# A change to a kernel

A Trainium2 kernel in Tile. Each change is traced through the code before it is run; then its result is given, and at the end why.

## The inputs

From the reference program:

~~~python
kernel_name = 'mk_seq_preln_d2_jaxref_r8_545c63'
~~~

The reference program's inputs, by name, type and shape:

~~~text
L0_attn_h_t: float32 [2, 1024, 128]
L0_attn_W_DQ: float32 [128, 32]
L0_attn_b_DQ: float32 [32]
L0_attn_W_UQ: float32 [32, 1024]
L0_attn_b_UQ: float32 [1024]
L0_attn_W_DKV: float32 [128, 32]
L0_attn_b_DKV: float32 [32]
L0_attn_W_UK: float32 [32, 1024]
L0_attn_b_UK: float32 [1024]
L0_attn_W_UV: float32 [32, 1024]
L0_attn_b_UV: float32 [1024]
L0_attn_W_QR: float32 [32, 256]
L0_attn_b_QR: float32 [256]
L0_attn_W_KR: float32 [128, 32]
L0_attn_b_KR: float32 [32]
L0_attn_W_O: float32 [1024, 128]
L0_attn_b_O: float32 [128]
L0_ffn_gate_w: float32 [8, 128]
L0_ffn_expert_gate: float32 [8, 352, 128]
L0_ffn_expert_up: float32 [8, 352, 128]
L0_ffn_expert_down: float32 [8, 128, 352]
L0_ffn_shared_gate: float32 [352, 128]
L0_ffn_shared_up: float32 [352, 128]
L0_ffn_shared_down: float32 [128, 352]
L1_attn_w_qkv: float32 [128, 384]
L1_attn_w_out: float32 [128, 128]
L1_ffn_Wr: float32 [128, 8]
L1_ffn_br: float32 [8]
L1_ffn_W1: float32 [8, 128, 128]
L1_ffn_b1: float32 [8, 128]
L1_ffn_W2: float32 [8, 128, 128]
L1_ffn_b2: float32 [8, 128]
~~~

## The kernel

This version passes the check below. Parts that the changes do not touch are left out, as marked.

~~~python
import math
from contextlib import ExitStack
from itertools import chain, islice, zip_longest
import ml_dtypes
import numpy as np
import concourse.bass as bass
import concourse.tile as tile
from concourse import mybir
from concourse.masks import make_identity
from concourse._compat import with_exitstack
F32 = mybir.dt.float32
BF16 = mybir.dt.bfloat16
I32 = mybir.dt.int32
AF = mybir.ActivationFunctionType
ALU = mybir.AluOpType
AX = mybir.AxisListType
PSUM = bass.MemoryType.PSUM
P = 128
B, S, D = 2, 1024, 128
NT = S // P
NTT = B * NT
NE = 8
LN_EPS = 1e-5
H0, DC, DR = 8, 32, 32
DA = DC + 1
QSCALE = 1.0 / math.sqrt(128 + DR)
FF = 352
FCH = ((0, 128), (128, 128), (256, 96))
WE = 2 * FF + 3 * D
NBLK = (2 * S + NE * (P - 1)) // P
H1, DH, NG = 16, 8, 4
SCALE1 = DH ** -0.5
MASKED = -(2.0 ** 100)
IN_ORDER = {mybir.EngineType.PE, mybir.EngineType.DVE, mybir.EngineType.Pool}
IN_ORDER.add(mybir.EngineType.SP)
ALL_IN_ORDER = IN_ORDER | {mybir.EngineType.Activation}
XB = 12
KP = 9 * DH
@with_exitstack
def two_layers(ctx: ExitStack, tc: tile.TileContext, a: dict, out: bass.AP):
    nc = tc.nc
    const = ctx.enter_context(tc.tile_pool(name="const", bufs=1))
    xt_pool = ctx.enter_context(tc.tile_pool(name="xt", bufs=2))
    small = ctx.enter_context(tc.tile_pool(name="small", bufs=3))
    ffn = ExitStack()
    w_ffn = ffn.enter_context(tc.tile_pool(name="w_ffn", bufs=1, side="right"))
    rt = ffn.enter_context(tc.tile_pool(name="rt", bufs=1, side="right"))
    x = const.tile([P, NTT, D], F32, name="x")
# ... lines 49 to 53 left out
    ident = const.tile([P, P], F32, name="ident")
    make_identity(nc, ident)
    identb = const.tile([P, P], BF16, name="identb")
    make_identity(nc, identb)
    mask_st = const.tile([P, P], BF16, name="mask_st")
# ... lines 59 to 63 left out
    mask_ts = const.tile([P, P], BF16, name="mask_ts")
# ... lines 65 to 69 left out
    mhalf = const.tile([P, NT], F32, name="mhalf")
    nc.gpsimd.memset(mhalf, -0.5)
    rev_i = const.tile([P, NE], I32, name="rev_i")
    nc.gpsimd.iota(rev_i, pattern=[[-1, NE]], base=NE, channel_multiplier=0)
    rev = const.tile([P, NE], F32, name="rev")
    nc.vector.tensor_copy(rev, rev_i)
    end_i = const.tile([P, 1], I32, name="end_i")
    nc.gpsimd.iota(end_i, pattern=[[0, 1]], base=NE * P, channel_multiplier=1)
    row_end = const.tile([P, 1], F32, name="row_end")
    nc.vector.tensor_copy(row_end, end_i)
    def load(name, shape, src):
        t = const.tile(shape, F32, name=name)
        nc.scalar.dma_start(t, src)
        return t
# ... lines 84 to 88 left out
    def layernorm_steps(b, bank, xt, keep=None, halves=(0, 1), fine=False, pool=False):
        stats = small.tile([P, NT, 6], F32, name="stats")
        mv = small.tile([P, NT, 2], F32, name="mv")
        rows = [4 * half + i for half in halves for i in range(4)]
# ... lines 93 to 97 left out
        rstd = small.tile([P, len(rows)], F32, name="rstd")
        inverse = rsqrt_pool if pool else rsqrt_steps
        for _ in inverse(mv[:, rows[0] : rows[-1] + 1, 1], rstd, len(rows)):
# ... lines 101 to 103 left out
        for m, n in enumerate(rows):
            if keep is None:
                xn = small.tile([P, D], F32, name="xn", bufs=4)
# ... lines 107 to 124 left out
    def rsqrt_steps(v, rstd, n):
        var = small.tile([P, n], F32, name="var")
        nc.vector.tensor_scalar(var, v, LN_EPS, None, ALU.add)
        half = small.tile([P, n], I32, name="vhalf")
# ... lines 129 to 132 left out
        fix = small.tile([P, n], F32, name="fix")
        for _ in range(4):
# ... lines 135 to 138 left out
    def rsqrt_pool(v, rstd, n):
        var = small.tile([P, n], F32, name="var")
        nc.gpsimd.tensor_scalar(var, v, LN_EPS, None, ALU.add)
        nc.gpsimd.tensor_tensor(rstd, var, mhalf[:, 0:n], ALU.pow)
        fix = small.tile([P, n], F32, name="fix")
        nc.gpsimd.tensor_tensor(fix, rstd, rstd, ALU.mult)
        nc.gpsimd.tensor_tensor(fix, fix, var, ALU.mult)
        nc.gpsimd.tensor_scalar(fix, fix, -0.5, 1.5, ALU.mult, ALU.add)
        nc.gpsimd.tensor_tensor(rstd, rstd, fix, ALU.mult)
        for _ in range(2):
            yield
    def spread(steps, n):
        for _ in steps:
            for _ in range(n):
                yield
    def top2_steps(s, n, low, found):
        for k in range(2):
            top = small.tile([P, n], F32, name=f"top{k}")
            nc.vector.tensor_reduce(top, s, AX.X, ALU.max)
            hot = small.tile([P, n, NE], F32, name=f"hot{k}")
            nc.vector.tensor_tensor(
                hot, s, top.unsqueeze(2).to_broadcast([P, n, NE]), ALU.is_equal
            )
            nc.vector.tensor_mul(hot, hot, rev.unsqueeze(1).to_broadcast([P, n, NE]))
            at = small.tile([P, n], F32, name=f"at{k}")
            nc.vector.tensor_reduce(at, hot, AX.X, ALU.max)
            nc.vector.tensor_tensor(
                hot, hot, at.unsqueeze(2).to_broadcast([P, n, NE]), ALU.is_equal
            )
            found.append((top, hot, at))
            if k == 0:
                yield
                rest = small.tile([P, n, NE], F32, name="rest")
                nc.vector.scalar_tensor_tensor(rest, hot, low, s, ALU.mult, ALU.add)
                s = rest
    def top2(s, n, low):
        found = []
        for _ in top2_steps(s, n, low, found):
            pass
        return found
    def after(n, steps, every=1):
        for _ in range(n):
            yield
        yield from spread(steps, every)
    def hurry(steps, n):
        for k, _ in enumerate(steps):
            if k % n == n - 1:
                yield
    def once(f, *args):
        f(*args)
        yield
    def beside(main, extras, ends=False):
        for _ in main:
            extras = [e for e in extras if next(e, e) is not e]
        while ends and extras:
            extras = [e for e in extras if next(e, e) is not e]
        return extras
    wall = w_ffn.tile([P, NE + 1, WE], F32, name="wall")
    xn_d = [tc.dram_tile([S, D], F32, name=f"xn{b}") for b in range(B)]
    ys_d = [tc.dram_tile([NBLK * P, D], F32, name=f"ys{b}") for b in range(B)]
    quot = ExitStack()
    u_pool = quot.enter_context(tc.tile_pool(name="u", bufs=2))
    w_vo = u_pool.tile([P, 2, D], F32, name="w_vo", bufs=1)
    late = []
    tri = rt.tile([P, P], BF16, name="tri")
# ... lines 204 to 208 left out
    onesq = rt.tile([P, P], BF16, name="onesq")
    nc.vector.memset(onesq, 1.0)
    before = rt.tile([P, NE, NE], F32, name="before")
# ... lines 212 to 216 left out
    def counted(name, shape, pattern, by_partition=0):
        t = rt.tile(shape, F32, name=name)
        i = rt.tile([P, P], I32, name="counted")
        n = 1
        for k in shape[1:]:
            n *= k
        nc.gpsimd.iota(i[:, 0:n], pattern=pattern, base=0, channel_multiplier=by_partition)
        nc.vector.tensor_copy(t if len(shape) == 2 else t.rearrange("p a b -> p (a b)"), i[:, 0:n])
        return t
    thr = counted("thr", [P, NE, NT], [[0, NE], [P, NT]])
    nth = counted("nth", [P, NBLK], [[1, NBLK]])
    col = counted("col", [P, P], [[1, P]])
    ids = counted("ids", [P, 2, NT], [[0, 2], [P, NT]], 1)
    PAD = 4
    cums = [rt.tile([P, PAD + NT, NE], BF16, name=f"cum{i}") for i in range(4)]
# ... lines 232 to 234 left out
    def route(b, bank, spare):
        xn = spare().rearrange("p (n d) -> p n d", d=D)
        xt = xt_pool.tile([P, S], F32, name="xt")
        yield from layernorm_steps(b, bank, xt, xn, fine=True, pool=True)
        nc.sync.dma_start(xn_d[b].rearrange("(n p) d -> p n d", p=P), xn)
        yield
# ... lines 241 to 246 left out
        top = small.tile([P, NT], F32, name="lmax")
        nc.vector.tensor_reduce(top, lg, AX.X, ALU.max)
        pr = rt.tile([P, NT, NE], F32, name="probs", bufs=2)
        bc = [P, NT, NE]
        nc.vector.tensor_tensor(pr, lg, top.unsqueeze(2).to_broadcast(bc), ALU.subtract)
        yield
        nc.scalar.activation(pr, pr, AF.Exp)
        yield
        tot = small.tile([P, NT], F32, name="tot")
        nc.vector.tensor_reduce(tot, pr, AX.X, ALU.add)
        nc.vector.reciprocal(tot, tot)
        nc.vector.tensor_mul(pr, pr, tot.unsqueeze(2).to_broadcast(bc))
        yield
        found = []
        for _ in top2_steps(pr, NT, -2.0, found):
            yield
        (v1, hot1, _), (v2, hot2, _) = found
        yield
        h0 = cums[0]
        nc.vector.tensor_tensor(h0[:, PAD:], hot1, hot2, ALU.add)
        for i in range(3):
            m = 1 << i
            nc.vector.tensor_tensor(
                cums[i + 1][:, PAD:], cums[i][:, PAD:], cums[i][:, PAD - m : PAD + NT - m], ALU.add
            )
        yield
        yield
        rk = bank()[:, 0 : (NT + 1) * NE].rearrange("p (n e) -> p n e", e=NE)
        nc.tensor.matmul(rk[:, 0:NT], tri, h0[:, PAD:], start=True, stop=False)
        nc.tensor.matmul(
            rk[:, 0:NT], onesq, cums[3][:, PAD - 1 : PAD + NT - 1], start=False, stop=True
        )
        nc.tensor.matmul(rk[:, NT], onesq, cums[3][:, PAD + NT - 1], start=True, stop=True)
# ... lines 280 to 282 left out
        t8 = rt.tile([P, NE, NT], F32, name="t8", bufs=2)
        nc.vector.tensor_tensor(
            t8, rk[:, NT].unsqueeze(2).to_broadcast([P, NE, NT]), thr, ALU.is_gt
        )
        nb = rt.tile([P, NE], F32, name="nblk", bufs=2)
        nc.vector.tensor_reduce(nb, t8, AX.X, ALU.add)
        nc.vector.tensor_tensor(
            t8, nb.unsqueeze(1).to_broadcast(sq), before, ALU.mult
        )
        yield
        first = rt.tile([P, NE], F32, name="fblk", bufs=2)
        nc.vector.tensor_reduce(first, t8, AX.X, ALU.add)
        at = rt.tile([P, NT, NE], F32, name="place", bufs=2)
        nc.vector.tensor_scalar(first, first, float(P), None, ALU.mult)
        nc.vector.tensor_tensor(
            at, rk[:, 0:NT], first.unsqueeze(1).to_broadcast(bc), ALU.add
        )
        yield
        pf = rt.tile([P, 2, NT], F32, name="posf", bufs=2)
        for k, hot in enumerate((hot1, hot2)):
            nc.vector.tensor_mul(hot, hot, at)
            nc.vector.tensor_reduce(pf[:, k, :], hot, AX.X, ALU.add)
        pos = const.tile([P, 2, NT], I32, name=f"pos{b}")
# ... lines 306 to 308 left out
        nc.vector.tensor_scalar(tot, tot, 1e-20, None, ALU.add)
        nc.vector.reciprocal(tot, tot)
        v = rt.tile([P, 2, NT], F32, name="v", bufs=2)
        for k, vk in enumerate((v1, v2)):
            nc.vector.tensor_mul(v[:, k, :], vk, tot)
        yield
        partf = []
        for k, (by, op) in enumerate(((P - 1, ALU.bitwise_and), (7, ALU.logical_shift_right))):
            ti = rt.tile([P, 2, NT], I32, name=f"part{k}")
            nc.vector.tensor_scalar(ti, pos, by, None, op)
            tf = rt.tile([P, 2, NT], F32, name=f"partf{k}")
# ... lines 320 to 322 left out
        rb = rt.tile([P, 2 * NT, 2, NBLK], F32, name="rb")
        def flat2(t):
            return t.rearrange("p k n -> p (k n)")
        nc.vector.tensor_tensor(
            rb[:, :, 0, :], nth.unsqueeze(1).to_broadcast(bc),
            flat2(partf[1]).unsqueeze(2).to_broadcast(bc), ALU.is_equal,
        )
        yield
        nc.vector.tensor_tensor(
            rb[:, :, 1, :], rb[:, :, 0, :], flat2(v).unsqueeze(2).to_broadcast(bc), ALU.mult
        )
        yield
        nc.vector.tensor_tensor(
            rb[:, :, 0, :], rb[:, :, 0, :], flat2(ids).unsqueeze(2).to_broadcast(bc), ALU.mult
        )
        of = rt.tile([P, 2, NBLK], F32, name="of", bufs=2)
        def one_hot(k):
            oh = spare().rearrange("p (n d) -> p n d", d=P)
            nc.vector.tensor_tensor(
                oh, col.unsqueeze(1).to_broadcast([P, NT, P]),
                partf[0][:, k, :].unsqueeze(2).to_broadcast([P, NT, P]), ALU.is_equal,
            )
            return oh
        yield
        ohs = [one_hot(0)]
# ... lines 348 to 350 left out
        for k in range(2):
# ... lines 352 to 359 left out
            if k == 0:
                nc.vector.tensor_copy(o2, pi)
            else:
                nc.vector.tensor_tensor(o2, o2, pi, ALU.add)
        row = rt.tile([P, NBLK], I32, name=f"row{b}")
        nc.vector.tensor_copy(row, of[:, 0, :])
        yield
        nc.vector.tensor_scalar(first, first, 1.0 / P, None, ALU.mult)
        nc.vector.tensor_tensor(first, first, nb, ALU.add)
        bc = [P, NBLK, NE]
        gone = rt.tile(bc, F32, name="gone")
        nc.vector.tensor_tensor(
            gone, nth.unsqueeze(2).to_broadcast(bc), first.unsqueeze(1).to_broadcast(bc), ALU.is_ge
        )
        ef = rt.tile([P, NBLK], F32, name="ef", bufs=2)
        nc.vector.tensor_reduce(ef, gone, AX.X, ALU.add)
        nc.vector.tensor_scalar(ef, ef, float(NE - 1), float(WE), ALU.min, ALU.mult)
        base = rt.tile([P, NBLK], I32, name=f"base{b}")
        nc.vector.tensor_scalar(base, ef, float(WE), None, ALU.add)
        routed[b] = xt, pos, base, row, of[:, 1, :]
        yield
    xb_pool = ffn.enter_context(tc.tile_pool(name="xb", bufs=XB, side="right"))
    xbs, turns = {}, set()
    def get(b):
        row = routed[b][3]
        for j in range(NBLK):
            while j >= XB and (b, (j - XB) // 4) not in turns:
                yield
            xb = xb_pool.tile([P, D], F32, name="xb")
# ... lines 389 to 395 left out
    with ExitStack() as att:
        ps = att.enter_context(tc.tile_pool(name="ps", bufs=3, space=PSUM))
        pn = att.enter_context(tc.tile_pool(name="pn", bufs=1, space=PSUM))
        pu = att.enter_context(tc.tile_pool(name="pu", bufs=1, space=PSUM))
        wa = att.enter_context(tc.tile_pool(name="wa", bufs=1))
        lat = att.enter_context(tc.tile_pool(name="lat", bufs=2))
        q_pool = att.enter_context(tc.tile_pool(name="q", bufs=6))
        e0_pool = att.enter_context(tc.tile_pool(name="e0", bufs=10))
        s_pool = att.enter_context(tc.tile_pool(name="s", bufs=4))
        def bank0():
            return ps.tile([P, 512], F32, tag="ps", name="bank0")
        def spare0():
            t = e0_pool.tile([P, 2, 512], F32, tag="ex0", name="spare")
            return t.rearrange("p a b -> p (a b)")
        quot_bank = [lambda: pn.tile([P, 512], F32, tag="pn", name="y")]
        w_up = q_pool.tile([P, 3, H0, DA], F32, tag="q2", name="w_up")
        nc.scalar.dma_start(w_up, a["w_up"])
        w_o = q_pool.tile([P, H0, D], F32, tag="q2", name="w_o")
        nc.scalar.dma_start(w_o, a["w_o"].rearrange("(h d) e -> d h e", d=P))
        g = wa.tile([DA, H0, DC + DR], F32, name="g")
# ... lines 416 to 427 left out
        gc = wa.tile([DA, H0], F32, name="gc")
        gp = ps.tile([P, H0, DA], F32, tag="ps", name="gp")
# ... lines 430 to 435 left out
        vo = ps.tile([P, 2, D], F32, tag="ps", name="vo")
# ... lines 437 to 444 left out
        bv = q_pool.tile([P, H0, P], F32, tag="q2", name="bv")
        nc.vector.tensor_copy(bv, w_up[:, 2, :, DC : DC + 1].to_broadcast([P, H0, P]))
        bo = ps.tile([P, D], F32, tag="ps", name="bo")
# ... lines 448 to 451 left out
        b_all = wa.tile([P, D], F32, name="b_all")
        nc.vector.tensor_tensor(b_all, bo, b_o, ALU.add)
        onesb = wa.tile([P, P], BF16, name="onesb")
        nc.vector.memset(onesb, 1.0)
        ones32 = wa.tile([P, DC], F32, name="ones32")
        nc.vector.memset(ones32, 1.0)
        mps = [wa.tile([P, 4, 4, 64], BF16, name=f"mp{i}") for i in range(2)]
        for t in mps:
            nc.gpsimd.memset(t, 0.0)
        mrs = [wa.tile([P, 2, S], BF16, name=f"mr{i}") for i in range(2)]
        ctx_b, qs, last_rows = {}, {}, {}
        def prepare(b):
            xt = xt_pool.tile([P, S], F32, name="xt")
            xn = e0_pool.tile([P, NT, D], F32, tag="ex0", name="xn0")
            yield from layernorm_steps(b, bank0, xt, xn)
            cq = lat.tile([DA, S], F32, name="cq")
            nc.gpsimd.memset(cq[DC:DA, :], 1.0)
            key2 = lat.tile([P, S], F32, name="key2")
            pq = ps.tile([P, S], F32, tag="ps", name="pcq")
            pk = ps.tile([P, S], F32, tag="ps", name="pk")
# ... lines 472 to 484 left out
            val = lat.tile([P, NT, DC], F32, name="val")
            pv = ps.tile([P, NT, DC], F32, tag="ps", name="pv")
# ... lines 487 to 494 left out
            cc = lat.tile([P, H0, NT], F32, name="cc")
            pc = ps.tile([P, NT, H0], F32, tag="ps", name="pc")
# ... lines 497 to 507 left out
        def queries(i):
# ... lines 509 to 511 left out
            for pr in range(2):
                pq = ps.tile([P, S], F32, tag="ps", name="pq")
# ... lines 514 to 519 left out
                q2 = q_pool.tile([P, S], F32, tag="q2", name="q2")
# ... lines 521 to 523 left out
        def maxima0(i):
            b, hg = divmod(i, 2)
            _, key2, _, cc = ctx_b[b]
            mx2 = small.tile([P, 4, NT, 2], F32, name="mx2a", bufs=2)
            rows = None
            for st in range(NT):
                for c in range(2):
                    for pr in range(2):
                        sc = ps.tile([P, 2, 512], F32, tag="ps", name="sc")
# ... lines 533 to 546 left out
                if st % 4 == 3:
                    half = st // 4
                    sts = slice(4 * half, 4 * half + 4)
                    m4 = small.tile([P, 4, 4], F32, name="m4", bufs=2)
# ... lines 551 to 557 left out
                    for k in range(3):
                        nc.vector.tensor_copy(mp[:, :, :, k], m4)
                        if k < 2:
                            r = small.tile([P, 4, 4], F32, name=f"mq{k}", bufs=2)
                            nc.vector.tensor_tensor(r, m4, mp[:, :, :, k], ALU.subtract)
                            m4 = r
                    def rows(half=half, mp=mp):
                        pm = ps.tile([P, 2, 512], F32, tag="ps", name="pm")
                        for j in range(4):
                            for n in range(4):
                                nc.tensor.matmul(
                                    pm[
                                        64 * (j % 2) : 64 * (j % 2) + 64, j // 2,
                                        n * P : (n + 1) * P,
                                    ],
                                    mp[:, j, n, :], identb, start=True, stop=True,
                                )
                        nc.scalar.copy(mrs[i % 2][:, :, 512 * half : 512 * half + 512], pm)
            last_rows[i] = rows
        def attend0(i):
# ... lines 578 to 580 left out
            def run():
                if late:
                    late.pop(0)()
            adder = nc.vector if i == 2 * B - 1 else nc.gpsimd
            for c in range(2):
# ... lines 586 to 588 left out
                for k in range(NT):
                    es = []
                    for pr in range(2):
                        sc = ps.tile([P, 2, 512], F32, tag="ps", name="sc")
# ... lines 593 to 604 left out
                        ex = e0_pool.tile([P, 2, 512], F32, name="ex0")
                        nc.scalar.activation(ex, sc, AF.Exp)
                        es.append(ex)
                        if k == 1:
                            t = s_pool.tile([P, 2, 512], F32, name="sum")
# ... lines 610 to 619 left out
                    if ud is None:
                        ud = pu.tile([P, 512], F32, tag="pu", name="ud")
                    def values(k=k, es=es, ud=ud):
                        for j in range(4):
                            nc.tensor.matmul(
                                ud[DC * j : DC * (j + 1), :], val[:, k, :],
                                es[j // 2][:, j % 2, :], start=(k == 0), stop=(k == NT - 1),
                            )
# ... lines 628 to 631 left out
                def end(c=c, ud=ud, sums=sums, es=es, values=values):
                    values()
                    us = u_pool.tile([P, 2, 512], F32, name="us", bufs=1)
                    nc.scalar.copy(us[:, 0, :], ud)
                    den = pn.tile([P, 512], F32, tag="pn", name="den")
# ... lines 637 to 643 left out
                    ot = u_pool.tile([P, 512], F32, name="ot0", bufs=1)
                    def divide(n):
                        cs = slice(n * P, (n + 1) * P)
                        rden = u_pool.tile([P, P], F32, name="rden")
                        nc.vector.reciprocal(rden, us[:, 1, cs])
                        nc.vector.tensor_tensor(ot[:, cs], us[:, 0, cs], rden, ALU.mult)
                    def add():
                        y = quot_bank[0]().rearrange("p (n d) -> p n d", d=D)
                        for n in range(4):
                            nc.tensor.matmul(
                                y[:, n, :], ot[:, n * P : (n + 1) * P], w_vo[:, hg, :],
                                start=True, stop=True,
                            )
                        n0 = b * NT + 4 * c
                        nc.vector.tensor_add(
                            x[:, n0 : n0 + 4, :], y, x[:, n0 : n0 + 4, :]
                        )
# ... lines 661 to 667 left out
        for _ in prepare(0):
            pass
        for _ in queries(0):
# ... lines 671 to 680 left out
            def more():
                if i == 1:
                    yield from prepare(1)
                if i + 1 < n:
                    yield from queries(i + 1)
# ... lines 686 to 694 left out
    ma = ctx.enter_context(tc.tile_pool(name="ma", bufs=2, space=PSUM, reuse_waits="tile"))
    sa = ctx.enter_context(tc.tile_pool(name="sa", bufs=3, space=PSUM, reuse_waits="tile"))
    pu1 = ctx.enter_context(tc.tile_pool(name="pu1", bufs=1, space=PSUM, reuse_waits="tile"))
    def banks():
        return ma.tile([P, 2, 512], F32, tag="ma", name="banks")
    def bank1():
        return sa.tile([P, 512], F32, tag="sa", name="bank1")
    hid = ffn.enter_context(tc.tile_pool(name="hid", bufs=2, side="right", reuse_waits="tile"))
    sgp = ffn.enter_context(tc.tile_pool(name="sg", bufs=2, side="right", reuse_waits="tile"))
    blk = ffn.enter_context(tc.tile_pool(name="blk", bufs=2, side="right", reuse_waits="tile"))
    hds = [blk.tile([P, 3 * D], F32, name=f"hds{i}", bufs=1) for i in range(3)]
    for t in hds:
        nc.gpsimd.memset(t[:, FF:], 0.0)
    def shared(b):
        xt = routed[b][0]
        for gi in range(2):
            cols = slice(512 * gi, 512 * (gi + 1))
            n0 = b * NT + 4 * gi
            hd = hid.tile([P, 3, 512], F32, name="hd")
            for c, (f0, fn) in enumerate(FCH):
                gu = ma.tile([P, 2, 512], F32, tag="ma", name="gu")
# ... lines 716 to 720 left out
                sl = sgp.tile([P, 512], F32, name="sl")
# ... lines 722 to 724 left out
            yield
            acc = bank1().rearrange("p (n d) -> p n d", d=D)
            for i in range(4):
                for c, (f0, fn) in enumerate(FCH):
                    c0 = 2 * FF + D * c
                    nc.tensor.matmul(
# ... lines 731 to 735 left out
    def blocks(b):
        _, _, base, row, weight = routed[b]
# ... lines 738 to 740 left out
        def turn(gi):
            j, m = groups[gi]
            tp = bank1()
            for i in range(m):
                nc.tensor.transpose(tp[:, i * P : (i + 1) * P], xbs[b, j + i], ident)
            xbt = blk.tile([P, 4 * P], F32, name="xbt")
            nc.scalar.copy(xbt[:, : m * P], tp[:, : m * P])
            xbts[gi] = xbt
            turns.add((b, gi))
        def up(j):
# ... lines 751 to 756 left out
            gu = ma.tile([P, 2, 512], F32, tag="ma", name="gub")
# ... lines 758 to 762 left out
            sl = sgp.tile([P, FF], F32, name="slb")
# ... lines 764 to 766 left out
        def mid(j):
            ht = bank1()[:, 0 : 3 * P].rearrange("p (c n) -> p c n", n=P)
            for c in range(3):
                nc.tensor.transpose(
                    ht[:, c, :], hds[j % 3][:, c * P : (c + 1) * P], ident
                )
            h = blk.tile([P, 3, P], F32, name="hts")
            nc.scalar.copy(h, ht)
            hts[j] = h
        ybs = {}
        def down(j):
            gi = j // 4
            if gi not in ybs:
                ybs[gi] = blk.tile([P, 4, D], F32, name="yb")
            y = pu1.tile([P, D], F32, tag="pu1", name="yblk")
            for c, (f0, fn) in enumerate(FCH):
                nc.tensor.matmul(
                    y, hts[j][:fn, c, :],
# ... lines 785 to 787 left out
            nc.vector.tensor_scalar(
                ybs[gi][:, j % 4, :], y, weight[:, j : j + 1], None, ALU.mult
            )
            j0, m = groups[gi]
# ... lines 792 to 794 left out
        for j in range(NBLK + 2):
# ... lines 796 to 803 left out
            yield
    def combine(b, half):
        pos = routed[b][1]
        for k in range(2):
            for n in range(4 * half, 4 * half + 4):
                nc.gpsimd.indirect_dma_start(
                    out=x[:, b * NT + n, :], out_offset=None, in_=ys_d[b],
                    in_offset=bass.IndirectOffsetOnAxis(ap=pos[:, k, n : n + 1], axis=0),
                    bounds_check=NBLK * P - 1, oob_is_err=True, compute_op=ALU.add,
                )
                yield
    def quotients():
        quot_bank[0] = bank1
        while late:
            late.pop(0)()
            if len(late) % 2 == 0:
                yield
    def spare1():
        return hid.tile([P, 3, 512], F32, tag="hd", name="spare")[:, 0:2].rearrange("p a b -> p (a b)")
    def experts():
        yield from blocks(0)
        passed.append("blocks")
        yield from shared(0)
        passed.append("shared")
        yield from shared(1)
        yield from blocks(1)
    passed = []
    def rows1():
        yield from hurry(route(1, bank1, spare1), 3)
        rows = get(1)
        while "blocks" not in passed:
            next(rows, None)
            yield
        for _ in range(2):
            next(rows, None)
            yield
        for half in range(2):
            for n, _ in enumerate(combine(0, half)):
                if n % 2:
                    next(rows, None)
                yield
            passed.append(half)
        yield from rows
    main = experts()
    extras = [ahead, quotients(), after(3, rows1())]
    with tc.manual_schedule(engines=ALL_IN_ORDER):
        extras = beside(islice(main, 8), extras)
    quot.close()
    early = ctx.enter_context(tc.tile_pool(name="early", bufs=1, reuse_waits="tile"))
    rope = ctx.enter_context(tc.tile_pool(name="rope", bufs=2, reuse_waits="tile"))
    qkp = [
        [early.tile([P, 4, S], BF16, name=f"{n}p{i}") for n in ("q", "k")] for i in range(3)
    ]
    WH, HV = 32, DH + 1
    vps = [early.tile([P, NT, H1 * HV + WH], F32, name=f"vp{b}") for b in range(B)]
    for t in vps:
        nc.gpsimd.memset(t, 1.0)
    ct = early.tile([P, S], F32, name="ct")
    nc.scalar.dma_start(ct, a["cos_t"])
    st_ = early.tile([P, S], F32, name="st")
    nc.scalar.dma_start(st_, a["sin_t"])
    ones1 = early.tile([1, P], F32, name="ones1")
# ... lines 866 to 868 left out
    def heads(b, half, xt):
        cols = slice(512 * half, 512 * (half + 1))
        yield from layernorm_steps(b, bank1, xt[:, cols], None, (half,), True, b == 1)
        if half == 0:
            first = early.tile([P, P], F32, name=f"first{b}")
            nc.vector.tensor_copy(first, xt[:, 0:1].to_broadcast([P, P]))
            firsts[b] = first
        def turned(i):
            ta = rope.tile([P, 512], F32, name="ta")
            tb = rope.tile([P, 512], F32, name="tb")
            pab = banks()
            for k, w in enumerate((w_qkv, w_rot)):
                nc.tensor.matmul(
                    pab[:, k, :], w[:, D * i : D * (i + 1)], xt[:, cols],
                    start=True, stop=True,
                )
            yield
            nc.vector.tensor_tensor(ta, pab[:, 0, :], ct[:, cols], ALU.mult)
            nc.vector.tensor_tensor(tb, pab[:, 1, :], st_[:, cols], ALU.mult)
            eng, lag = (nc.gpsimd, 2) if b else (nc.vector, 1)
            eng.tensor_tensor(ta, ta, tb, ALU.add)
            for k in range(3):
                for _ in range(lag):
                    yield
                h = rope.tile([P, 512], BF16, name=f"qk{k}")
                nc.scalar.copy(h, ta)
                nc.sync.dma_start(parts_d[b][i, k, :, cols], h)
                if b == 0 and half == 1:
                    due.append(fetch(0, [(k, i)]))
                if k < 2:
                    yield
                    eng.tensor_tensor(ta, ta, h, ALU.subtract)
            yield
        due = []
        for _ in zip_longest(turned(0), chain([0], turned(1))):
            yield
            while len(due) > 2:
                next(due.pop(0))
        for f in due:
            yield
            next(f)
        if half:
            pv = banks().rearrange("p a (n d) -> p (a n) d", d=D)
            for n in range(NT):
                nc.tensor.matmul(
                    pv[:, n, :], xt[:, n * P : (n + 1) * P], w_qkv[:, 2 * D : 3 * D],
                    start=True, stop=True,
                )
            nc.scalar.copy(
                vps[b][:, :, 0 : H1 * HV].rearrange("p n (h d) -> p n h d", d=HV)[:, :, :, 0:DH],
                pv.rearrange("p n (h d) -> p n h d", d=DH),
            )
            yield
    def wait_for(what, steps):
        while what not in passed:
            yield
        yield from steps
    def fetch(i, whats=None):
        b, gr = divmod(i, NG)
        rows = slice(4 * DH * gr, 4 * DH * (gr + 1))
        for k, what in whats or [(k, what) for k in range(3) for what in range(2)]:
            for n in range(3):
                pair = 3 * k + n if what == 0 else 3 * n + k
                nc.sync.dma_start(
                    qkp[i % 3][what][DH * pair : DH * (pair + 1)].rearrange("d j s -> d (j s)"),
                    parts_d[b][what, k, rows, :].rearrange("(d j) s -> d (j s)", j=4),
                )
            yield
    def halves(i):
        return (1, 0) if i < B * NG - 1 else (0, 1)
    def maxima(i):
        qp, kp = qkp[i % 3]
        mx = small.tile([P, 4, NT], F32, name="mx")
        mx2 = small.tile([P, 4, NT // 2, 2], F32, name="mx2")
        ready = []
        def tile_of(st, c, heads):
            s0 = st * P
            c0, c1 = 512 * c, min(s0 + P, 512 * c + 512)
            w = c1 - c0
            sc = banks()
            if len(heads) == 4:
                sc = sc.rearrange("p a (b w) -> p (a b) w", b=2)
            for n, j in enumerate(heads):
                diag = c1 == s0 + P
                nc.tensor.matmul(
                    sc[:, n, 0:w], qp[0:KP, j, s0 : s0 + P], kp[0:KP, j, c0:c1],
                    start=True, stop=not diag,
                )
# ... lines 957 to 960 left out
            hs = slice(heads[0], heads[-1] + 1)
            to = mx[:, hs, st] if st < NT // 2 else mx2[:, hs, st - NT // 2, c]
            nc.vector.tensor_reduce(to, sc[:, :, 0:w], AX.X, ALU.max, negate=True)
        def send(half, mp):
            tp = sa.tile([48, P], BF16, tag="sa", name="tp_m")
            nc.tensor.transpose(tp, mp.rearrange("p k j n -> p (k j n)"), identb)
            mt = small.tile([48, P], BF16, name="mt")
            nc.vector.tensor_copy(mt, tp)
            md = tc.dram_tile([48, P], BF16, name=f"md{i}_{half}")
            nc.sync.dma_start(md, mt)
            nc.sync.dma_start(
                qp[KP : KP + 3, :, 512 * half : 512 * (half + 1)].rearrange(
                    "k j (n s) -> k j n s", s=P
                ),
                md.rearrange("(k j n) s -> k j n s", k=3, j=4),
            )
        def take():
            if ready and ready[0][0] == 0:
                ready.pop()[1]()
            elif ready:
                ready[0][0] -= 1
        for half in halves(i):
            for st in range(4 * half + 3, 4 * half - 1, -1):
                for c in range(half + 1):
                    w = min(st * P + P - 512 * c, 512)
                    for heads in ((0, 1, 2, 3),) if w <= 256 else ((0, 1), (2, 3)):
                        tile_of(st, c, heads)
                        take()
                        if (st, c, heads[-1]) != (4 * half, half, 3):
                            yield
            m4 = mx[:, :, 4 * half : 4 * half + 4]
            if half:
                nc.vector.tensor_tensor(m4, mx2[:, :, :, 0], mx2[:, :, :, 1], ALU.min)
            mp = small.tile([P, 3, 4, 4], BF16, name="mp")
            rest = m4
            for k in range(3):
                if k < 2:
                    nc.gpsimd.tensor_copy(mp[:, k], rest)
                    r = small.tile([P, 4, 4], F32, name=f"mr{k}") if k == 0 else mp[:, 2]
                    nc.gpsimd.tensor_tensor(r, rest, mp[:, k], ALU.subtract)
                    rest = r
            ready.append([1, lambda half=half, mp=mp: send(half, mp)])
            yield
        late.append(ready.pop()[1])
    def both_heads(b, xt):
        halves = [heads(b, half, xt) for half in range(2)]
        ready = [2 * b + half for half in range(2)]
        return [wait_for(n, after(6 if b == 0 else 3, h)) for n, h in zip(ready, halves)]
    def heads0():
        xt = xt_pool.tile([P, S], F32, name="xt")
        for _ in hurry(zip_longest(*both_heads(0, xt)), 2):
            yield
        yield
        passed.append("fetched")
        yield from after(4, fetch(1))
    def results1():
        for half in range(2):
            yield from spread(combine(1, half), 2)
            passed.append(2 + half)
    def heads1():
        xt = xt_pool.tile([P, S], F32, name="xt")
        for _ in zip_longest(*both_heads(1, xt)):
            yield
    late = []
    first_maxima = wait_for("fetched", maxima(0))
    with tc.manual_schedule(engines=ALL_IN_ORDER):
        for _, kp in qkp:
            nc.sync.dma_start(kp[KP : KP + 3].rearrange("k j s -> k (j s)"), a["ones"])
        extras += [heads0(), first_maxima]
        extras = beside(main, extras)
        extras += [results1(), heads1()]
        while first_maxima in extras:
            extras = beside(islice([0], 1), extras)
    ffn.close()
    u1_pool = ctx.enter_context(tc.tile_pool(name="u1", bufs=6, reuse_waits="tile"))
    e_pool = ctx.enter_context(tc.tile_pool(name="e", bufs=17, reuse_waits="tile"))
    o_pool = ctx.enter_context(tc.tile_pool(name="o", bufs=2, reuse_waits="tile"))
    f_pool = ctx.enter_context(tc.tile_pool(name="f", bufs=2, reuse_waits="tile"))
    us = {}
    def attend(i):
        b, gr = divmod(i, NG)
        qp, kp = qkp[i % 3]
        us[i] = u1_pool.tile([P, S], F32, name="u1")
        up = None
        steps = [(c, k) for c in halves(i) for k in range(4 * c + 4)]
        for n, (c, k) in enumerate(steps):
            t0 = k * P
            c0, lo, hi = 512 * c, max(512 * c, t0), 512 * c + 512
            w = hi - lo
            m = 1 if w > 256 else 2
            es = []
            for j0 in range(0, 4, m):
                sc = bank1().rearrange("p (m w) -> p m w", m=m)
                for j in range(m):
                    nc.tensor.matmul(
                        sc[:, j, 0:w], kp[0 : KP + 3, j0 + j, t0 : t0 + P],
                        qp[0 : KP + 3, j0 + j, lo:hi], start=True, stop=True,
                    )
                ex = e_pool.tile([P, 512], F32, name="ex").rearrange("p (m w) -> p m w", m=m)
                nc.scalar.activation(ex[:, :, 0:w], sc[:, :, 0:w], AF.Exp, scale=SCALE1)
                if lo == t0:
                    on = ex[:, :, 0:P]
                    nc.gpsimd.affine_select(
                        out=on, in_=on, compare_op=ALU.is_ge, fill=0.0, base=0,
                        pattern=[[0, m], [1, P]], channel_multiplier=-1,
                    )
                es += [ex[:, j, 0:w] for j in range(m)]
                if m == 1 and j0 == 1:
                    yield
            if n % 2 == 0:
                flush()
            if k == 0:
                up = pu1.tile([P, 512], F32, tag="pu1", name="up")
            def values(c=c, k=k, lo=lo, c0=c0, es=es, up=up, end=(t0 + P == hi)):
                for j in range(4):
                    h = HV * (4 * gr + j)
                    nc.tensor.matmul(
                        up[WH * j : WH * (j + 1), lo - c0 :],
                        vps[b][:, k, h : h + WH], es[j],
                        start=(k == 0), stop=end,
                    )
                if end:
                    nc.scalar.copy(us[i][:, 512 * c : 512 * (c + 1)], up)
            late.append(values)
            yield
    def flush():
        for f in late:
            f()
        late.clear()
    chosen = {}
    def choose(b):
        pv = bank1()
        nc.tensor.matmul(
            pv[:, 0:P], w_qkv[:, 2 * D : 3 * D], firsts[b], start=True, stop=True
        )
        v0 = f_pool.tile([P, P], F32, name="v0")
        nc.vector.tensor_copy(v0, pv[:, 0:P])
        yield
        pr = bank1()
        nc.tensor.matmul(pr[:, 0:D], v0, w_out1, start=True, stop=False)
        nc.tensor.matmul(pr[:, 0:D], ones1, x[0:1, b * NT, :], start=False, stop=True)
        r0 = f_pool.tile([P, D], F32, name="r0")
        nc.vector.tensor_copy(r0, pr[:, 0:D])
        stats = f_pool.tile([P, 6], F32, name="rstats")
        mv = f_pool.tile([P, 2], F32, name="rmv")
        nc.vector.bn_stats(stats, r0)
        nc.vector.bn_aggr(mv, stats)
        rstd = f_pool.tile([P, 1], F32, name="rrstd")
        yield from rsqrt_pool(mv[:, 1:2], rstd, 1)
        nc.vector.tensor_scalar(r0, r0, mv[:, 0:1], rstd, ALU.subtract, ALU.mult)
        yield
        yield
        pt = bank1()
        nc.tensor.transpose(pt[:, 0:P], r0, ident)
        rt0 = f_pool.tile([P, P], F32, name="rt0")
        nc.vector.tensor_copy(rt0, pt[:, 0:P])
        yield
        rt = bank1()
        nc.tensor.matmul(rt[:, :NE], rt0, w_r, start=True, stop=True)
        rs = small.tile([P, 1, NE], F32, name="rs")
        nc.vector.tensor_tensor(rs[:, 0, :], rt[:, :NE], b_r, ALU.add)
        w1, w2, b1, b2 = [], [], [], []
        for k, (_, _, at) in enumerate(top2(rs, 1, -3.0e38)):
            row = f_pool.tile([P, 1], I32, name=f"row{k}")
            nc.vector.tensor_scalar(row, at, float(-P), row_end, ALU.mult, ALU.add)
            ex = f_pool.tile([P, 1], I32, name=f"exp{k}")
            nc.vector.tensor_scalar(ex, at, -1.0, float(NE), ALU.mult, ALU.add)
            for kept, name, src, idx, width, last in (
                (w1, "w1", "w1", row, D, NE * D - 1), (b1, "b1", "b1", row, 1, NE * D - 1),
                (w2, "w2", "w2", row, D, NE * D - 1), (b2, "b2", "b2", ex, D, NE - 1),
            ):
                t = f_pool.tile([P, width], F32, name=f"{name}_{k}")
                nc.gpsimd.indirect_dma_start(
                    out=t, out_offset=None, in_=a[src],
                    in_offset=bass.IndirectOffsetOnAxis(ap=idx, axis=0),
                    bounds_check=last, oob_is_err=True,
                )
                kept.append(t)
                yield
        yield
        bsum = f_pool.tile([P, D], F32, name="bsum")
        nc.gpsimd.tensor_tensor(bsum, b2[0], b2[1], ALU.add)
        nc.gpsimd.tensor_scalar(bsum, bsum, 0.5, None, ALU.mult)
        chosen[b] = (w1, w2, b1, bsum)
        yield
    def finish(b, half):
        ot = o_pool.tile([P, 512], F32, name="ot")
        for i in range(4):
            s0 = (4 * half + i) * P
            tp = bank1().rearrange("p (h d) -> p h d", d=WH)
            for gr in range(NG):
                nc.tensor.transpose(
                    tp[:, 4 * gr : 4 * gr + 4, :], us[NG * b + gr][:, s0 : s0 + P], ident
                )
            yield
            rden = small.tile([P, H1], F32, name="rden")
            nc.vector.reciprocal(rden, tp[:, :, DH])
            o = o_pool.tile([P, H1 * DH], F32, name="o")
            nc.vector.tensor_tensor(
                o.rearrange("p (h d) -> p h d", d=DH), tp[:, :, 0:DH],
                rden.unsqueeze(2).to_broadcast([P, H1, DH]), ALU.mult,
            )
            yield
            po = bank1()
            nc.tensor.transpose(po[:, 0:P], o, ident)
            nc.scalar.copy(ot[:, i * P : (i + 1) * P], po[:, 0:P])
            yield
        py = bank1().rearrange("p (n d) -> p n d", d=D)
        for i in range(4):
            nc.tensor.matmul(
                py[:, i, :], ot[:, i * P : (i + 1) * P], w_out1, start=True, stop=True
            )
        n0 = b * NT + 4 * half
        nc.vector.tensor_add(x[:, n0 : n0 + 4, :], py, x[:, n0 : n0 + 4, :])
        yield
        xt = o_pool.tile([P, 512], F32, name="xth")
        yield from layernorm_steps(b, bank1, xt, None, (half,), True, True)
        w1, w2, b1, bsum = chosen[b]
        nc.vector.tensor_tensor(
            x[:, n0 : n0 + 4, :], x[:, n0 : n0 + 4, :],
            bsum.unsqueeze(1).to_broadcast([P, 4, D]), ALU.add,
        )
        hs = []
        for k in range(2):
            ph = bank1()
            nc.tensor.matmul(ph, w1[k], xt, start=True, stop=True)
            hk = f_pool.tile([P, 512], F32, name=f"h{k}", bufs=1)
            nc.scalar.activation(hk, ph, AF.Gelu, bias=b1[k])
            hs.append(hk)
            yield
        py = bank1().rearrange("p (n d) -> p n d", d=D)
        for i in range(4):
            for k in range(2):
                nc.tensor.matmul(
                    py[:, i, :], hs[k][:, i * P : (i + 1) * P], w2[k],
                    start=(k == 0), stop=(k == 1),
                )
        res = f_pool.tile([P, 4, D], F32, name="res")
        nc.vector.scalar_tensor_tensor(
            res, py, 0.5, x[:, n0 : n0 + 4, :], ALU.mult, ALU.add
        )
        nc.sync.dma_start(
            out[n0 * P : (n0 + 4) * P, :].rearrange("(n p) d -> p n d", p=P), res
        )
        yield
    n = B * NG
    for i in range(1, n + 1):
        passes = []
        if i < n:
            passes.append(maxima(i))
        passes.append(attend(i - 1))
        if i + 1 < n:
            extras.append(after(1, fetch(i + 1)))
        b, gr = divmod(i, NG)
        if gr == 1:
            extras.append(after(4, choose(b), 3))
        if gr == 0:
            first, other = halves(i - 1)
            extras.append(after(18 if first else 9, finish(b - 1, first)))
            extras.append(after(30, finish(b - 1, other)))
        with tc.manual_schedule(engines=ALL_IN_ORDER if i < 4 else IN_ORDER):
            extras = beside(zip_longest(*passes), extras)
            if i == n:
                flush()
                extras = beside((), extras, True)
def kernel(**inputs):
    import numpy as np
    import concourse.bacc as bacc
    from concourse.bass_utils import run_bass_kernel_spmd
    i = {k: np.asarray(v) for k, v in inputs.items()}
    def l0(k):
        return i["L0_attn_" + k]
    def with_bias(w):
        return np.concatenate([l0("W_" + w), l0("b_" + w)[None]], axis=0)
    def ffn(w):
        return np.concatenate([i["L0_ffn_shared_" + w][None], i["L0_ffn_expert_" + w]], axis=0)
    def by_column(w):
        return w.reshape(-1, w.shape[1] // (4 * DH), 4, DH).swapaxes(2, 3).reshape(w.shape)
    half = np.arange(0, 8, 2, dtype=np.float32) / np.float32(8)
    freqs = np.arange(S, dtype=np.float32)[:, None] * (
        np.float32(1.0) / np.power(np.float32(10000.0), half)
    )[None, :].astype(np.float32)
    arrays = {
# ... lines 1244 to 1263 left out
        "w_rot": by_column(
            i["L1_attn_w_qkv"][:, : 2 * D]
            .reshape(D, 2 * H1, 2, DH // 2)[:, :, ::-1]
            .reshape(D, 2 * D)
        ),
        "cos_t": by_column(np.tile(np.cos(freqs), (1, 2 * H1))).T,
        "sin_t": by_column(
            np.tile(np.concatenate([-np.sin(freqs), np.sin(freqs)], axis=1), (1, H1))
# ... lines 1272 to 1282 left out
    args = {
        k[3:-5]: nc.dram_tensor(k, v.shape, mybir.dt.from_np(v.dtype), kind="ExternalInput").ap()
        for k, v in arrays.items()
    }
    out = nc.dram_tensor("out_0_dram", (B * S, D), F32, kind="ExternalOutput").ap()
    with tile.TileContext(nc) as tc:
        two_layers(tc, args, out)
    r = run_bass_kernel_spmd(nc, [arrays], core_ids=[0])
    return r.results[0]["out_0_dram"].reshape(B, S, D)
~~~

## The check

Each version is built for the chip and then run in the instruction-level simulator with its race detector on. The run must end, and the outputs must be finite and agree with the reference within bounds. A version can fail by a data race, a semaphore race, a deadlock, NaN or inf, wrong values, a read of memory that it has not written, or a refusal by the build. The simulator fills memory that was never written with NaN and refuses most reads of bytes that still belong to an earlier tile. Tile gives a tile its slot at its first write; tiles of one tag take their slots in the order in which the code first writes them, while other ready work may be reordered; a deadlock over slots is found when the kernel is built.

## Change 1, to the kernel above

~~~diff
--- before.py
+++ after.py
@@ -269,8 +269,8 @@
             nc.vector.tensor_tensor(
                 cums[i + 1][:, PAD:], cums[i][:, PAD:], cums[i][:, PAD - m : PAD + NT - m], ALU.add
             )
-        yield
-        yield
+        for _ in range(4):
+            yield
         rk = bank()[:, 0 : (NT + 1) * NE].rearrange("p (n e) -> p n e", e=NE)
         nc.tensor.matmul(rk[:, 0:NT], tri, h0[:, PAD:], start=True, stop=False)
         nc.tensor.matmul(
@@ -838,9 +838,8 @@
             next(rows, None)
             yield
         for half in range(2):
-            for n, _ in enumerate(combine(0, half)):
-                if n % 2:
-                    next(rows, None)
+            for _ in hurry(combine(0, half), 2):
+                next(rows, None)
                 yield
             passed.append(half)
         yield from rows
@@ -993,11 +992,12 @@
                 nc.vector.tensor_tensor(m4, mx2[:, :, :, 0], mx2[:, :, :, 1], ALU.min)
             mp = small.tile([P, 3, 4, 4], BF16, name="mp")
             rest = m4
+            eng = nc.gpsimd if i else nc.vector
             for k in range(3):
                 if k < 2:
-                    nc.gpsimd.tensor_copy(mp[:, k], rest)
+                    eng.tensor_copy(mp[:, k], rest)
                     r = small.tile([P, 4, 4], F32, name=f"mr{k}") if k == 0 else mp[:, 2]
-                    nc.gpsimd.tensor_tensor(r, rest, mp[:, k], ALU.subtract)
+                    eng.tensor_tensor(r, rest, mp[:, k], ALU.subtract)
                     rest = r
             ready.append([1, lambda half=half, mp=mp: send(half, mp)])
             yield
@@ -1005,24 +1005,26 @@
     def both_heads(b, xt):
         halves = [heads(b, half, xt) for half in range(2)]
         ready = [2 * b + half for half in range(2)]
-        return [wait_for(n, after(6 if b == 0 else 3, h)) for n, h in zip(ready, halves)]
+        return [wait_for(n, after(wait, h)) for n, h, wait in zip(ready, halves, (3, 3) if b else (10, 16))]
     def heads0():
         xt = xt_pool.tile([P, S], F32, name="xt")
         for _ in hurry(zip_longest(*both_heads(0, xt)), 2):
             yield
-        yield
+        for _ in range(3):
+            yield
         passed.append("fetched")
         yield from after(4, fetch(1))
     def results1():
         for half in range(2):
-            yield from spread(combine(1, half), 2)
+            yield from combine(1, half)
             passed.append(2 + half)
     def heads1():
         xt = xt_pool.tile([P, S], F32, name="xt")
         for _ in zip_longest(*both_heads(1, xt)):
             yield
+        passed.append("heads1")
     late = []
-    first_maxima = wait_for("fetched", maxima(0))
+    first_maxima = wait_for("fetched", hurry(maxima(0), 2))
     with tc.manual_schedule(engines=ALL_IN_ORDER):
         for _, kp in qkp:
             nc.sync.dma_start(kp[KP : KP + 3].rearrange("k j s -> k (j s)"), a["ones"])
@@ -1145,25 +1147,30 @@
         yield
     def finish(b, half):
         ot = o_pool.tile([P, 512], F32, name="ot")
-        for i in range(4):
-            s0 = (4 * half + i) * P
-            tp = bank1().rearrange("p (h d) -> p h d", d=WH)
-            for gr in range(NG):
-                nc.tensor.transpose(
-                    tp[:, 4 * gr : 4 * gr + 4, :], us[NG * b + gr][:, s0 : s0 + P], ident
-                )
-            yield
-            rden = small.tile([P, H1], F32, name="rden")
-            nc.vector.reciprocal(rden, tp[:, :, DH])
-            o = o_pool.tile([P, H1 * DH], F32, name="o")
-            nc.vector.tensor_tensor(
-                o.rearrange("p (h d) -> p h d", d=DH), tp[:, :, 0:DH],
-                rden.unsqueeze(2).to_broadcast([P, H1, DH]), ALU.mult,
-            )
-            yield
-            po = bank1()
-            nc.tensor.transpose(po[:, 0:P], o, ident)
-            nc.scalar.copy(ot[:, i * P : (i + 1) * P], po[:, 0:P])
+        tps, os = {}, {}
+        for i in range(6):
+            if i < 4:
+                s0 = (4 * half + i) * P
+                tp = bank1().rearrange("p (h d) -> p h d", d=WH)
+                for gr in range(NG):
+                    nc.tensor.transpose(
+                        tp[:, 4 * gr : 4 * gr + 4, :], us[NG * b + gr][:, s0 : s0 + P], ident
+                    )
+                tps[i] = tp
+            if 0 <= i - 1 < 4:
+                tp = tps[i - 1]
+                rden = small.tile([P, H1], F32, name="rden")
+                nc.vector.reciprocal(rden, tp[:, :, DH])
+                o = o_pool.tile([P, H1 * DH], F32, name="o")
+                nc.vector.tensor_tensor(
+                    o.rearrange("p (h d) -> p h d", d=DH), tp[:, :, 0:DH],
+                    rden.unsqueeze(2).to_broadcast([P, H1, DH]), ALU.mult,
+                )
+                os[i - 1] = o
+            if i >= 2:
+                po = bank1()
+                nc.tensor.transpose(po[:, 0:P], os[i - 2], ident)
+                nc.scalar.copy(ot[:, (i - 2) * P : (i - 1) * P], po[:, 0:P])
             yield
         py = bank1().rearrange("p (n d) -> p n d", d=D)
         for i in range(4):
@@ -1210,14 +1217,14 @@
             passes.append(maxima(i))
         passes.append(attend(i - 1))
         if i + 1 < n:
-            extras.append(after(1, fetch(i + 1)))
+            extras.append(after(1, wait_for("heads1" if i + 1 == NG else "fetched", fetch(i + 1))))
         b, gr = divmod(i, NG)
         if gr == 1:
             extras.append(after(4, choose(b), 3))
         if gr == 0:
             first, other = halves(i - 1)
             extras.append(after(18 if first else 9, finish(b - 1, first)))
-            extras.append(after(30, finish(b - 1, other)))
+            extras.append(after(30 if i < n else 21, finish(b - 1, other)))
         with tc.manual_schedule(engines=ALL_IN_ORDER if i < 4 else IN_ORDER):
             extras = beside(zip_longest(*passes), extras)
             if i == n:
~~~

### Trace

1. The hunks in order.
 - `route`: two yields become four before `rk = bank()`. Step timing only.
 - `rows1`: `combine(0, half)` runs two steps a round through `hurry`, one `next(rows)` each. Touches `x`, `ys_d[0]`, `xbs`.
 - `maxima`: for i = 0 the `mp`/`mr0` split moves from Pool to Vector.
 - `both_heads`: waits (6, 6) become (10, 16) for b = 0. For b = 1 they stay (3, 3).
 - `heads0`: three yields before `"fetched"`. `results1`: `spread(..., 2)` goes. `heads1`: appends `"heads1"`. `first_maxima`: two maxima steps a round.
 - `finish`: the four-block loop becomes a six-trip pipeline. Tags `sa` (3), `o` (2), `rden` (3), `ot` (2).
 - Outer loop: `fetch(i + 1)` waits on a flag, and the last half starts after 21 rather than 30.

2. `route`. The values crossing the new yields, among them `h0`, `cums`, `hot1`, `hot2` and `v1`/`v2`, already crossed two yields. In `rows1` route runs three steps a round, so at most about one round is added. `shared(1)` needs `routed[1]` only after `blocks(0)` (NBLK = 3064 // 128 = 23, so 25 yields) and all of `shared(0)`. Part of `route`, and the loop that drives `route(0)`, are left out.

3. `combine(0, half)` makes 8 yields. `hurry(.., 2)` yields at k = 1, 3, 5, 7, so 4 rounds with 4 `next(rows)`, the same number as before. All 8 DMAs are still emitted before `passed.append(half)`. Let M be the round in which "blocks" is passed. Two rounds follow, flag 0 comes at M+6 and flag 1 at M+10 (before: M+10 and M+18).

4. Does the LayerNorm of layer 1 now read `x` before `shared(0)` adds to it? `heads0` runs two zip steps a round. Half 0 starts at M+6+5 = M+11 (was M+13), half 1 at M+10+8 = M+18 (was M+21). `shared(0)` starts at M. Its yields are partly left out. The printed `yield` per `gi` plus one per chunk and one at the end would make about 10 rounds, with the adds near M+4 and M+9. That precedes M+11 and M+18. Nothing printed puts the adds later, but the count is not fully visible.

5. The `xt` slots (2): the tile of `heads0` reuses `route(0)`'s, which `shared(0)` reads. By the same estimate those reads come by about M+8, before the first write after M+11. The tile of `heads1` comes after `main` has ended, so after `shared(1)`.

6. The fetches inside `heads(0, 1)` read all columns of `parts_d[0]`. Is half 0 always ahead? The starts are 7 rounds, or 14 zip steps, apart, and half 0 runs the same steps without fetches. Each of its writes is emitted first. `ta` at lag 1: `turned(0)` writes in step 2 and reads last in step 7, `turned(1)` 3 to 8. Half 1 writes at 16 and 17, so two slots suffice.

7. `heads1` is tighter. `results1` now takes 8 rounds a half, so flags 2 and 3 are 8 rounds apart and both waits are 3: distance 8. With lag 2, `turned` has matmuls in segment 1, the write of `ta` in 2, copies in 4, 7 and 10. The last read of `ta` is in zip step 10 for `turned(0)` and 11 for `turned(1)`. Half 1 writes its first `ta` at 2+8 = 10 and its second at 3+8 = 11. Tag `ta` has two slots. Does half 1 ask before half 0's read is emitted? `zip_longest(*both_heads(1, xt))` advances half 0 first, so `nc.scalar.copy(h, ta)` of step 10 precedes the write in the same round. Step 11 is alike. It fits with nothing to spare. The two LayerNorms are called with equal arguments but for the half, so the distance should hold. Their printed tags `stats`, `mv`, `rstd` have three slots for two halves. Their inner bank and `xn` use is left out.

8. `pab` is live over one yield: written in step 1, read in step 2. `turned(0)` reads before `turned(1)` allocates. Half 1, 8 steps behind, does not overlap that window, so at most one of the two `ma` slots is held while maxima writes and reduces its tile in one step.

9. `first_maxima`: maxima has 14 yields for half 1 and 6 for half 0, so 20, and hurried 10. "fetched" is appended in round t. `after(4, fetch(1))` emits its parts at t+4, t+5, t+6. `first_maxima` ends at about t+10, so `fetch(1)` is emitted before `maxima(1)`. On its end `late.append(ready.pop()[1])` still runs, and `attend(0)` flushes at n = 0 before reading columns of half 0.

10. The Vector split for i = 0: `tensor_copy` F32 to BF16 and a `tensor_tensor` with both inputs in SBUF at partition 0. Legal for that engine; the Trainium skill says a same-engine read after write needs a semaphore on Vector, and Tile generates it from the tracked accesses. `mp[:, 0..2]` are all written before `send`.

11. Does gating `fetch(4)` on "heads1" let `maxima(4)` read old bytes in `qkp[1]`? A pass has 20 rounds: `attend` yields 12+2 for c = 1 and 6 for c = 0. Counted from the end of main, half 1 of `heads1` starts at about 19, then L LayerNorm steps, 11 zip steps, the `pv` step. It ends near 32+L. Pass i = 3 ends 60 rounds or more after the end of main, so L may reach about 24. The old code, with half 1 starting at 35, had to write `parts_d[1]` before an ungated fetch at round 42 plus at most some 21 rounds of first maxima, which bounds L near 17. So `fetch(4)`, three rounds, is emitted before round 60. The other fetches find "fetched" already passed, because `first_maxima` waited for it.

12. `finish`, by trips. i=0: tp0. i=1: tp1, read tp0, o0. i=2: tp2, read tp1, o1, po from o0. i=4: read tp3, o3, po from o2. i=5: po from o3, columns 384:512 of `ot`. All four blocks are covered, `(i - 2) * P : (i - 1) * P` being right.
 Tag `o`: o_{i-1} is written in trip i after o_{i-3} was read in trip i-1, so two live, two slots.
 Tag `sa`: tp_{i-1} and tp_i live, then po after tp_{i-1}'s reads are emitted. One `tp` is held over a yield, as before. With one LayerNorm bank of the other half, tp_i takes the third slot and po waits for earlier Vector reads. No cycle.
 The two loops do not overlap: starts 18 and 30, or 9 and 21, six trips each.

13. The last pass: `after(21, finish(1, 1))` reads `us[7][:, 512:]`. `halves(7)` is (0, 1), so columns 512: come last, in `flush()` after 20 rounds. The 21st `next` is still a yield and the 22nd starts the body, after the flush. Half 0 starts at the 10th; its values were flushed at n = 4, around round 7. Closed.

14. `chosen[b]`: `choose` has 16 yields, spread 3, so 48 rounds plus 4 from the start of pass 1 or 5. It ends in pass 3 or 7, before `finish` needs it. `u1` with 6 slots: `us[6]` is written in pass 7, after `finish(0, ..)` in passes 4 and 5.

15. Weighing: no certain fault is found. The riskiest new access is the first `ta` write of half 1 in `heads1`, at the very step of half 0's last read, closed by the order of `zip_longest(*both_heads(1, xt))`. What remains is hidden yield counts in `shared` and `layernorm_steps`, where a slot deadlock would be the likely form. The forecast is a pass.

Verdict before the run: it passes the check (chance of passing: 80 in 100).

### Result

The version passed the check. It also gave the right result on a Trainium2 chip.

## Why change 1 passed

A near version produced NaN or inf:

~~~text
NonfiniteError: parts1_3284 has 16384 nan elements, 50%
~~~

From that version to this one:

~~~diff
--- before.py
+++ after.py
@@ -1017,5 +1017,5 @@
     def results1():
         for half in range(2):
-            yield from spread(combine(1, half), 2)
+            yield from combine(1, half)
             passed.append(2 + half)
     def heads1():
@@ -1023,4 +1023,5 @@
         for _ in zip_longest(*both_heads(1, xt)):
             yield
+        passed.append("heads1")
     late = []
     first_maxima = wait_for("fetched", hurry(maxima(0), 2))
@@ -1217,5 +1218,5 @@
         passes.append(attend(i - 1))
         if i + 1 < n:
-            extras.append(after(1, fetch(i + 1)))
+            extras.append(after(1, wait_for("heads1" if i + 1 == NG else "fetched", fetch(i + 1))))
         b, gr = divmod(i, NG)
         if gr == 1:
~~~

The most fragile place is the read of `parts_d[1]` by `fetch(4)`, queued in pass i = 3. Tile derives dependencies from emission order, so a fetch emitted before the `nc.sync.dma_start(parts_d[b][i, k, :, cols], h)` of `heads(1, 1)` waits for nothing and reads unwritten DRAM. This rule comes from the code's way of emitting work; the message confirms it.

The new gate, `wait_for("heads1" if i + 1 == NG else "fetched", fetch(i + 1))`, holds the fetch until `heads1` has ended, when both halves are emitted. `yield from combine(1, half)` also brings half 1's start from about round 35 after the end of `main` to about 19.

The near version lacked these lines, but had `hurry(maxima(0), 2)`. One fetch reads 32 rows by 1024 columns, 32768 elements; 16384 NaN is exactly one 512-column half. That half is likely half 1, because half 0 starts earlier. The passing kernel before the change had no gate; only round counts protected it, among them the 20 rounds of unhurried `first_maxima`, now 10.

The gate sets only the earliest time. `fetch(4)` must also be emitted before `maxima(4)`. Half 1 ends near 32+L, L being the LayerNorm's partly unseen steps; with L near 17 or less, six more rounds end near 55, before pass 4 at 60 or later.

The trace in hindsight. Step 11 decided it: it places `heads1` and the gated `fetch(4)` before `maxima(4)`. It says that the old code had to write `parts_d[1]` before the ungated fetch, but uses this only to bound L. It never asks whether that order would survive the shorter `first_maxima`, and step 15 ranks the `ta` slots first instead.

Step 9 is false: "emits its parts at t+4, t+5, t+6". `fetch` yields once per `(k, what)`, six times, so t+4 to t+9. The first maxima ends at t+10, so the order holds by one round. Step 11 repeats it in "`fetch(4)`, three rounds"; it is six, and 60 is still not reached.

Steps 4, 5, 7 and 11 rested on left-out yields of `shared` and `layernorm_steps`. The pass settles those doubts for this version, including the `ta` slots and the `shared(0)` order.

To carry over. When a change shortens or delays generator steps that emit DRAM writes and reads in separate streams, check that every write is emitted before its fetch, by a flag rather than by round counts, and that the gated fetch still precedes its own reader.
